# A change to a kernel

A Trainium2 kernel in Tile for eight cores. Each change is traced through the code before it is run; then its result is given, and at the end why.

## The inputs

From the reference program:

~~~python
kernel_name = 'mk_adaln_d1_jaxref_r8_c41acb'
~~~

The reference program's inputs, by name, type and shape, before any split over the cores:

~~~text
L0_attn_x: bfloat16 [16, 256, 128]
L0_attn_Wk: bfloat16 [128, 128]
L0_attn_Wq: bfloat16 [128, 128]
L0_attn_Wv: bfloat16 [128, 128]
L0_ffn_gate_w: bfloat16 [64, 128]
L0_ffn_gate_bias: bfloat16 [64]
L0_ffn_eg_w: bfloat16 [64, 64, 128]
L0_ffn_eu_w: bfloat16 [64, 64, 128]
L0_ffn_ed_w: bfloat16 [64, 128, 64]
L0_ffn_sg_w: bfloat16 [128, 128]
L0_ffn_su_w: bfloat16 [128, 128]
L0_ffn_sd_w: bfloat16 [128, 128]
L0_c: bfloat16 [16, 128]
L0_wmod: bfloat16 [128, 768]
~~~

## The kernel

This version passes the check below.

~~~python
import concourse.bass as bass
from concourse import mybir
BF = mybir.dt.bfloat16
F32 = mybir.dt.float32
I32 = mybir.dt.int32
ALU = mybir.AluOpType
ACT = mybir.ActivationFunctionType
AX = mybir.AxisListType
ET = mybir.EngineType
RG = [list(range(8))]
STATIC_PAIRS = 12
DIRECT_PAIRS = 2
def input_shard_spec():
    eight = ("core_a", "core_b", "hbm")
    return {
        "L0_attn_x": (eight, None, None),
        "L0_c": (eight, None),
        "L0_ffn_eg_w": (eight, None, None),
        "L0_ffn_eu_w": (eight, None, None),
        "L0_ffn_ed_w": (eight, None, None),
    }
def kernel(tc, ins, outs):
    nc = tc.nc
    with (
        nc.allow_low_precision("bf16 matmul operands"),
        nc.allow_non_contiguous_dma("small strided loads"),
        tc.tile_pool(name="const", bufs=1) as cp,
        tc.tile_pool(name="w", bufs=1) as wp,
        tc.tile_pool(name="act", bufs=1) as ap,
        tc.tile_pool(name="work", bufs=3) as kp,
        tc.tile_pool(name="ps", bufs=2, space=bass.MemoryType.PSUM) as ps,
        tc.manual_schedule(),
    ):
        body(tc, nc, ins, outs, cp, wp, ap, kp, ps)
def body(tc, nc, ins, outs, cp, wp, ap, kp, ps):
    every = wp.tile([128, 64, 2, 64], BF, name="every")
    everyd = wp.tile([64, 64, 128], BF, name="everyd")
    oall = [ap.tile([128, 8, 2, 128], BF, name=f"oall{b}") for b in range(2)]
    with tc.collective(replica_groups=RG, shared_outs=[every[:], everyd[:], oall[0][:], oall[1][:]], sems=4) as cc:
        program(tc, nc, ins, outs, cp, wp, ap, kp, ps, cc, every, everyd, oall)
def program(tc, nc, ins, outs, cp, wp, ap, kp, ps, cc, every, everyd, oall):
    out = outs[0]
    x = ins["L0_attn_x"]
    sm_scale = 128.0 ** -0.5
    V, S, P, T, G = nc.vector, nc.scalar, nc.sync, nc.tensor, nc.gpsimd
    def tp():
        return ps.tile([128, 4, 128], BF, tag="tp", name="tp")
    def mm(tag="mm", bufs=2):
        return ps.tile([128, 512], F32, tag=tag, name=tag, bufs=bufs)
    def warm(n, tag="mm2"):
        scratch = mm(tag)
        for _ in range(n):
            T.matmul(scratch[:], lhsT=ident[:], rhs=wmod[:, 0:512], start=True, stop=True)
    xb = ap.tile([128, 4, 128], BF, name="xb")
    wqk = cp.tile([128, 2, 128], BF, name="wqk")
    wv = cp.tile([128, 128], BF, name="wv")
    cT = cp.tile([128, 2], BF, name="cT")
    wmod = cp.tile([128, 768], BF, name="wmod")
    egn = wp.tile([128, 4, 128], BF, name="egn")
    eun = wp.tile([128, 4, 128], BF, name="eun")
    edn = wp.tile([128, 8, 64], BF, name="edn")
    edp = wp.tile([128, 8, 64], BF, name="edp")
    shn = cp.tile([128, 3, 128], BF, name="shn")
    gwn = cp.tile([64, 128], BF, name="gwn")
    gbias = cp.tile([128, 64], BF, name="gbias")
    edv = ins["L0_ffn_ed_w"][:, :, :].rearrange("e h i -> h e i")
    P.dma_start(out=xb[:, 0:2, :], in_=x[0].rearrange("(p h) d -> p h d", h=2))
    S.dma_start(out=cT[:], in_=ins["L0_c"][:, :].rearrange("b d -> d b"))
    P.dma_start(out=xb[:, 2:4, :], in_=x[1].rearrange("(p h) d -> p h d", h=2))
    S.dma_start(out=wmod[:], in_=ins["L0_wmod"][:, :])
    P.dma_start(out=wqk[:, 0, :], in_=ins["L0_attn_Wq"][:, :])
    P.dma_start(out=wqk[:, 1, :], in_=ins["L0_attn_Wk"][:, :])
    P.dma_start(out=egn[:], in_=ins["L0_ffn_eg_w"][:, :, :].flatten_outer_dims().rearrange("(p q) h -> p q h", q=4))
    P.dma_start(out=eun[:], in_=ins["L0_ffn_eu_w"][:, :, :].flatten_outer_dims().rearrange("(p q) h -> p q h", q=4))
    P.dma_start(out=edn[:], in_=edv)
    P.dma_start(out=gwn[:], in_=ins["L0_ffn_gate_w"][:, :])
    P.dma_start(out=wv[:], in_=ins["L0_attn_Wv"][:, :])
    P.dma_start(out=gbias[:], in_=ins["L0_ffn_gate_bias"][:].unsqueeze(0).to_broadcast([128, 64]))
    P.dma_start(out=shn[:, 0, :], in_=ins["L0_ffn_sg_w"][:, :])
    P.dma_start(out=shn[:, 1, :], in_=ins["L0_ffn_su_w"][:, :])
    P.dma_start(out=shn[:, 2, :], in_=ins["L0_ffn_sd_w"][:, :])
    S.preload_act_table_set("natural_log_exp_and_others")
    ident = cp.tile([128, 128], BF, name="ident")
    identf = cp.tile([128, 128], F32, name="identf")
    cent = cp.tile([128, 128], F32, name="cent")
    mask = cp.tile([128, 128], BF, name="mask")
    eps = cp.tile([128, 1], F32, name="eps")
    tri = cp.tile([64, 64], BF, name="tri")
    onesb = cp.tile([128, 1], BF, name="onesb")
    evec = cp.tile([64, 1], BF, name="evec")
    iotas = cp.tile([64, 64], F32, name="iotas")
    PT = ap.tile([128, 2, 2, 256], BF, name="PT")
    Va = ap.tile([128, 4, 130], BF, name="Va")
    eall = wp.tile([64, 64, 64], BF, name="eall")
    eallf = eall[:].rearrange("e s i -> e (s i)")
    G.memset(eps[:], 1e-5)
    G.memset(ident[:], 0.0)
    G.affine_select(out=ident[:], in_=ident[:], compare_op=ALU.not_equal, fill=1.0, base=0, pattern=[[-1, 128]], channel_multiplier=1)
    G.memset(mask[:], 0.0)
    G.affine_select(out=mask[:], in_=mask[:], compare_op=ALU.is_ge, fill=-1e30, base=0, pattern=[[-1, 128]], channel_multiplier=1)
    G.memset(PT[:, :, 1, 0:128], 0.0)
    G.memset(Va[:, :, 128:130], 1.0)
    G.memset(cent[:], -1.0 / 128.0)
    G.affine_select(out=cent[:], in_=cent[:], compare_op=ALU.not_equal, fill=127.0 / 128.0, base=0, pattern=[[-1, 128]], channel_multiplier=1)
    G.tensor_copy(identf[:], ident[:])
    G.memset(onesb[:], 1.0)
    G.memset(tri[:], 0.0)
    G.affine_select(out=tri[:], in_=tri[:], compare_op=ALU.is_ge, fill=1.0, base=0, pattern=[[-1, 64]], channel_multiplier=1)
    G.affine_select(out=tri[:], in_=tri[:], compare_op=ALU.not_equal, fill=-64.0, base=0, pattern=[[-1, 64]], channel_multiplier=1)
    G.iota(iotas[:], pattern=[[1, 64]], base=-64, channel_multiplier=0, allow_small_or_imprecise_dtypes=True)
    G.iota(evec[:], pattern=[[0, 1]], base=0, channel_multiplier=1, allow_small_or_imprecise_dtypes=True)
    for q in range(2):
        G.tensor_copy(eall[:, 24 * q:24 + 40 * q, :], ident[0:64, 24 * q:24 + 40 * q].unsqueeze(2).to_broadcast([64, 24 + 16 * q, 64]))
        if q == 0:
            G.tensor_copy(edp[:].rearrange("h e (q p) -> h e q p", q=4), edn[:].rearrange("h e (p q) -> h e q p", q=4))
    def rstd(mv, b, rs):
        s = slice(2 * b, 2 * b + 2)
        S.activation(out=rs[:, s], in_=mv[:, s, 1], func=ACT.Ln, bias=eps[:])
        S.activation(out=rs[:, s], in_=rs[:, s], func=ACT.Exp, scale=-0.5)
    st1 = ap.tile([128, 4, 6], F32, name="st1")
    mv1 = ap.tile([128, 4, 2], F32, name="mv1")
    rs1 = ap.tile([128, 4], F32, name="rs1")
    nm1 = ap.tile([128, 4], F32, name="nm1")
    xn = ap.tile([128, 4, 128], BF, name="xn")
    th = cp.tile([128, 2], F32, name="th")
    sc2 = cp.tile([128, 2], F32, name="sc2")
    sres = cp.tile([128, 2], F32, name="sres")
    scT = cp.tile([128, 3, 2], BF, name="scT")
    wqkT = cp.tile([128, 2, 128], BF, name="wqkT")
    amat = cp.tile([128, 128], BF, name="amat")
    hT = ap.tile([128, 512], BF, name="hT")
    def normalize(j):
        V.tensor_scalar(out=xn[:, j, :], in0=xb[:, j, :], scalar1=mv1[:, j, 0:1], scalar2=rs1[:, j:j + 1], op0=ALU.subtract, op1=ALU.mult)
    S.activation(out=th[:], in_=cT[:], func=ACT.Exp, scale=-1.0)
    V.bn_stats(out=st1[:, 0, :], in_=xb[:, 0, :])
    V.bn_stats(out=st1[:, 1, :], in_=xb[:, 1, :])
    V.bn_aggr(out=mv1[:, 0, :], in_=st1[:, 0, :])
    V.bn_aggr(out=mv1[:, 1, :], in_=st1[:, 1, :])
    rstd(mv1, 0, rs1)
    V.bn_stats(out=st1[:, 2, :], in_=xb[:, 2, :])
    V.tensor_scalar(out=th[:], in0=th[:], scalar1=1.0, scalar2=None, op0=ALU.add)
    V.bn_stats(out=st1[:, 3, :], in_=xb[:, 3, :])
    V.reciprocal(sc2[:], th[:])
    V.bn_aggr(out=mv1[:, 2, :], in_=st1[:, 2, :])
    V.bn_aggr(out=mv1[:, 3, :], in_=st1[:, 3, :])
    V.tensor_tensor(out=sres[:], in0=sc2[:], in1=cT[:], op=ALU.mult)
    rstd(mv1, 1, rs1)
    normalize(0)
    V.tensor_copy(scT[:, 0, :], sres[:])
    normalize(1)
    V.tensor_tensor(out=sres[:], in0=sres[:], in1=scT[:, 0, :], op=ALU.subtract)
    V.scalar_tensor_tensor(out=nm1[:, 3:4], in0=mv1[:, 3:4, 0], scalar=-1.0, in1=rs1[:, 3:4], op0=ALU.mult, op1=ALU.mult)
    V.tensor_copy(scT[:, 1, :], sres[:])
    normalize(2)
    V.tensor_tensor(out=sres[:], in0=sres[:], in1=scT[:, 1, :], op=ALU.subtract)
    pwt = tp()
    T.transpose(pwt[:, 0, :], wqk[:, 0, :], ident[:])
    T.transpose(pwt[:, 1, :], wqk[:, 1, :], ident[:])
    S.copy(wqkT[:], pwt[:, 0:2, :])
    S.activation(out=xn[:, 3, :], in_=xb[:, 3, :], func=ACT.Identity, scale=rs1[:, 3:4], bias=nm1[:, 3:4])
    px = ps.tile([128, 4, 128], BF, tag="pf", name="px")
    px1 = ps.tile([128, 4, 128], BF, tag="pf", name="px1")
    for j in range(2):
        T.transpose(px[:, j, :], xn[:, j, :], ident[:])
    pm = mm()
    for k, j in enumerate((0, 1, 3, 4)):
        for q in range(2):
            T.matmul(pm[:, 2 * k:2 * k + 2], lhsT=wmod[:, 128 * j:128 * j + 128], rhs=scT[:, q, :], start=q == 0, stop=q == 1)
    modT = cp.tile([128, 4, 2], F32, name="modT")
    pmv = pm[:, 0:8].rearrange("d (j b) -> d j b", j=4)
    V.tensor_copy(modT[:, 0::2, :], pmv[:, 0::2, :])
    V.tensor_scalar(out=modT[:, 1::2, :], in0=pmv[:, 1::2, :], scalar1=1.0, scalar2=None, op0=ALU.add)
    V.tensor_copy(scT[:, 2, :], sres[:])
    pa = mm()
    T.matmul(pa[:, 0:128], lhsT=wqkT[:, 0, :], rhs=wqkT[:, 1, :], start=True, stop=True)
    S.activation(out=amat[:], in_=pa[:, 0:128], func=ACT.Copy, scale=sm_scale)
    for j in range(2):
        T.transpose(px1[:, j, :], xn[:, 2 + j, :], ident[:])
    V.tensor_scalar(out=hT[:, 0:256].rearrange("d (p h) -> d h p", h=2), in0=px[:, 0:2, :],
                    scalar1=modT[:, 1, 0:1], scalar2=modT[:, 0, 0:1], op0=ALU.mult, op1=ALU.add)
    S.activation(out=hT[:, 256:512].rearrange("d (p h) -> d h p", h=2), in_=px1[:, 0:2, :], func=ACT.Identity,
                 scale=modT[:, 1, 1:2], bias=modT[:, 0, 1:2])
    gates = cp.tile([128, 2, 256], F32, name="gates")
    gsg = cp.tile([128, 2, 256], F32, name="gsg")
    gabs = cp.tile([128, 2, 256], F32, name="gabs")
    def gate_rows(g):
        pg = mm()
        w = wmod[:, 128 * (2 + 3 * g):128 * (3 + 3 * g)]
        for b in range(2):
            for q in range(3):
                T.matmul(pg[:, 128 * b:128 * b + 128], lhsT=scT[:, q, b:b + 1].to_broadcast([128, 128]), rhs=w, start=q == 0, stop=q == 2)
        V.tensor_scalar(out=gsg[:, g, :], in0=pg[:, 0:256], scalar1=0.0, scalar2=0.5, op0=ALU.is_ge, op1=ALU.subtract)
        S.activation(out=gabs[:, g, :], in_=pg[:, 0:256], func=ACT.Abs, scale=2.0)
    def gate_clamp(g, eng):
        if eng is V:
            V.scalar_tensor_tensor(out=gates[:, g, :], in0=gabs[:, g, :], scalar=0.5, in1=gsg[:, g, :], op0=ALU.max, op1=ALU.mult)
        else:
            G.tensor_scalar(out=gabs[:, g, :], in0=gabs[:, g, :], scalar1=0.5, scalar2=None, op0=ALU.max)
            G.tensor_tensor(out=gates[:, g, :], in0=gabs[:, g, :], in1=gsg[:, g, :], op=ALU.mult)
    mine = wp.tile([128, 8, 2, 64], BF, name="mine")
    mined = wp.tile([64, 8, 128], BF, name="mined")
    pw = {}
    def up_turn(w):
        pw[w] = pt = tp()
        src = (egn, eun)[w]
        for q in range(4):
            T.transpose(pt[:, q, :], src[:, q, :], ident[:])
    def up_copy(w, eng):
        o = mine[:, :, w, :].rearrange("h e (q p) -> h q e p", q=4)
        i = pw[w][:, :, :].rearrange("h q (e p) -> h q e p", e=8)
        (V.tensor_copy if eng is V else S.copy)(o, i)
    def down_turn():
        pw["d"] = pt = tp()
        for k in range(4):
            T.transpose(pt[:, k, :], edp[:, 2 * k:2 * k + 2, :].rearrange("h e i -> h (e i)"), ident[:])
    def down_copy(g):
        V.tensor_copy(mined[:, g::2, :], pw["d"][64 * g:64 * g + 64, :, :])
    def gather_weights():
        cc.remote_dma_broadcast_einops(every[:].rearrange("p (r e) w i -> p r (e w i)", r=8), mine[:].rearrange("p e w i -> p (e w i)"), remote_sem=cc.sems[0], repeat="R p f -> S p R f")
        cc.remote_dma_broadcast_einops(everyd[:].rearrange("p (r e) h -> p r (e h)", r=8), mined[:].rearrange("p e h -> p (e h)"), remote_sem=cc.sems[1], repeat="R p f -> S p R f")
    GT = ap.tile([128, 512], BF, name="GT")
    mx = ap.tile([128, 4], F32, name="mx")
    Pm = ap.tile([128, 2, 384], BF, name="Pm")
    x1 = ap.tile([128, 4, 128], F32, name="x1")
    rsm = ap.tile([128, 4], F32, name="rsm")
    pS = {}
    pV = {}
    pO = {}
    def proj(b):
        t0 = 256 * b
        pG = mm("mm2", 2)
        T.matmul(pG[:, 0:256], lhsT=amat[:], rhs=hT[:, t0:t0 + 256], start=True, stop=True)
        S.copy(GT[:, t0:t0 + 256], pG[:, 0:256])
    def value(b):
        t0 = 256 * b
        pV[b] = p = mm()
        for k in range(2):
            T.matmul(p[:, 128 * k:128 * k + 128], lhsT=hT[:, t0 + 128 * k:t0 + 128 * k + 128], rhs=wv[:], start=True, stop=True)
    def value_copy(b):
        V.tensor_tensor(out=Va[:, 2 * b:2 * b + 2, 0:128], in0=pV[b][:, 0:256].rearrange("t (h d) -> t h d", h=2),
                        in1=gates[:, 0, 128 * b:128 * b + 128].unsqueeze(1).to_broadcast([128, 2, 128]), op=ALU.mult)
    def score(b):
        t0 = 256 * b
        tag = ("pf", "mm2")[b]
        s = pS[b, 0] = mm(tag, 2)
        T.matmul(s[:, 0:128], lhsT=ident[:], rhs=mask[:], start=True, stop=False)
        T.matmul(s[:, 0:128], lhsT=GT[:, t0:t0 + 128], rhs=hT[:, t0:t0 + 128], start=False, stop=True)
        s = pS[b, 1] = mm(tag, 2)
        T.matmul(s[:, 0:256], lhsT=GT[:, t0 + 128:t0 + 256], rhs=hT[:, t0:t0 + 256], start=True, stop=False)
        T.matmul(s[:, 128:256], lhsT=ident[:], rhs=mask[:], start=False, stop=True)
    def rowmax(b, i):
        j = 2 * b + i
        V.tensor_reduce(out=mx[:, j:j + 1], in_=pS[b, i][:, 0:128 + 128 * i], axis=AX.X, op=ALU.max, negate=True)
        S.activation(out=Pm[:, b, 128 * i:128 + 256 * i], in_=pS[b, i][:, 0:128 + 128 * i], func=ACT.Exp, bias=mx[:, j:j + 1])
    def turn(b):
        pt = tp()
        for k in range(3):
            T.transpose(pt[:, k, :], Pm[:, b, 128 * k:128 * k + 128], ident[:])
        S.copy(PT[:, b, 0, :], pt[:, 0:2, :].rearrange("m k n -> m (k n)"))
        S.copy(PT[:, b, 1, 128:256], pt[:, 2, :])
    def attend(b):
        for h in range(2):
            po = pO[b, h] = mm("pf", 2)
            for k in range(2):
                T.matmul(po[:, 0:129], lhsT=PT[:, b, k, h::2], rhs=Va[:, 2 * b + k, 0:129], start=k == 0, stop=k == 1)
    def residual(b):
        for h in range(2):
            V.reciprocal(rsm[:, 2 * b + h:2 * b + h + 1], pO[b, h][:, 128:129])
        for h in range(2):
            j = 2 * b + h
            V.scalar_tensor_tensor(out=x1[:, j, :], in0=pO[b, h][:, 0:128], scalar=rsm[:, j:j + 1], in1=xb[:, j, :], op0=ALU.mult, op1=ALU.add)
    biasb = cp.tile([128, 64], F32, name="biasb")
    gwT = cp.tile([128, 64], F32, name="gwT")
    gwb = cp.tile([128, 2, 64], F32, name="gwb")
    gwc = cp.tile([128, 2, 64], F32, name="gwc")
    lc = cp.tile([128, 2, 64], F32, name="lc")
    shT = cp.tile([128, 3, 128], BF, name="shT")
    def router_turn():
        pt = tp()
        T.transpose(pt[:, 0, 0:64], gwn[:], ident[0:64, 0:64])
        S.copy(gwT[:], pt[:, 0, 0:64])
        for b in range(2):
            G.tensor_scalar(out=gwb[:, b, :], in0=gwT[:], scalar1=modT[:, 3, b:b + 1], scalar2=None, op0=ALU.mult)
    def router_weights():
        pc = mm()
        T.matmul(pc[:, 0:128], lhsT=cent[:], rhs=gwb[:].rearrange("d b e -> d (b e)"), start=True, stop=True)
        for b in range(2):
            T.matmul(pc[:, 128 + 64 * b:192 + 64 * b], lhsT=modT[:, 2, b:b + 1].to_broadcast([128, 128]), rhs=gwT[:], start=True, stop=True)
        S.copy(gwc[:].rearrange("d b e -> d (b e)"), pc[:, 0:128])
        S.copy(lc[:].rearrange("d b e -> d (b e)"), pc[:, 128:256])
    st2 = ap.tile([128, 4, 6], F32, name="st2")
    mv2 = ap.tile([128, 4, 2], F32, name="mv2")
    rs2 = ap.tile([128, 4], F32, name="rs2")
    xn2 = ap.tile([128, 4, 128], BF, name="xn2")
    x1T = ap.tile([128, 512], F32, name="x1T")
    h2 = ap.tile([128, 512], BF, name="h2")
    lg = ap.tile([128, 4, 64], F32, name="lg")
    sg = ap.tile([128, 4, 64], F32, name="sg")
    pX = {}
    pL = {}
    def stats2(b):
        for j in (2 * b, 2 * b + 1):
            V.bn_stats(out=st2[:, j, :], in_=x1[:, j, :])
        for j in (2 * b, 2 * b + 1):
            V.bn_aggr(out=mv2[:, j, :], in_=st2[:, j, :])
        rstd(mv2, b, rs2)
    def x1_turn(b):
        pX[b] = p = mm()
        for j in range(2):
            T.transpose(p[:, 128 * j:128 * j + 128], x1[:, 2 * b + j, :], identf[:])
        S.copy(x1T[:, 256 * b:256 * b + 256], p[:, 0:256])
    def logits(b):
        pL[b] = p = mm("mm2", 2)
        for j in range(2):
            t = 2 * b + j
            T.matmul(p[:, 64 * j:64 * j + 64], lhsT=x1T[:, 128 * t:128 * t + 128], rhs=gwc[:, b, :], start=True, stop=True)
    def scale_logits(b):
        for j in (2 * b, 2 * b + 1):
            V.scalar_tensor_tensor(out=lg[:, j, :], in0=pL[b][:, 64 * (j % 2):64 * (j % 2) + 64], scalar=rs2[:, j:j + 1], in1=lc[:, b, :],
                                   op0=ALU.mult, op1=ALU.add)
        q = slice(2 * b, 2 * b + 2)
        S.activation(out=sg[:, q, :], in_=lg[:, q, :], func=ACT.Exp, scale=-1.0)
        S.activation(out=sg[:, q, :], in_=sg[:, q, :], func=ACT.Ln, bias=1.0)
        S.activation(out=sg[:, q, :], in_=sg[:, q, :], func=ACT.Exp, scale=-1.0)
    def norm2(b):
        for j in (2 * b, 2 * b + 1):
            G.tensor_scalar(out=xn2[:, j, :], in0=x1[:, j, :], scalar1=mv2[:, j, 0:1], scalar2=rs2[:, j:j + 1], op0=ALU.subtract, op1=ALU.mult)
    def norm2_turn(b):
        pt = tp()
        for j in range(2):
            T.transpose(pt[:, j, :], xn2[:, 2 * b + j, :], ident[:])
        S.activation(out=h2[:, 256 * b:256 * b + 256], in_=pt[:, 0:2, :].rearrange("d j t -> d (j t)"), func=ACT.Identity,
                     scale=modT[:, 3, b:b + 1], bias=modT[:, 2, b:b + 1])
    score2 = ap.tile([128, 4, 64], F32, name="score2")
    gmx = ap.tile([128, 4, 8], F32, name="gmx")
    gs = ap.tile([128, 4, 8], F32, name="gs")
    gm = ap.tile([128, 4, 8], F32, name="gm")
    ms = ap.tile([128, 4, 64], F32, name="ms")
    top = ap.tile([128, 4, 8], F32, name="top")
    ws = ap.tile([128, 4], F32, name="ws")
    rw = ap.tile([128, 4], F32, name="rw")
    sel = ap.tile([128, 4, 64], F32, name="sel")
    comb = ap.tile([128, 4, 64], BF, name="comb")
    def route(b):
        q = slice(2 * b, 2 * b + 2)
        js = (2 * b, 2 * b + 1)
        yield V.tensor_tensor(out=score2[:, q, :], in0=sg[:, q, :], in1=biasb[:].unsqueeze(1).to_broadcast([128, 2, 64]), op=ALU.add)
        yield V.tensor_reduce(out=gmx[:, q, :].rearrange("t j g -> t (j g)"), in_=score2[:, q, :].rearrange("t j (g e) -> t (j g) e", g=8),
                              axis=AX.X, op=ALU.max)
        for j in js:
            V.max(out=gs[:, j, :], in_=gmx[:, j, :])
        yield
        yield V.tensor_tensor(out=gm[:, q, :], in0=gmx[:, q, :], in1=gs[:, q, 3:4].to_broadcast([128, 2, 8]), op=ALU.is_ge)
        yield V.tensor_tensor(out=ms[:, q, :].rearrange("t j (g e) -> t (j g) e", g=8),
                              in0=score2[:, q, :].rearrange("t j (g e) -> t (j g) e", g=8),
                              in1=gm[:, q, :].rearrange("t j g -> t (j g)").unsqueeze(2).to_broadcast([128, 16, 8]), op=ALU.mult)
        for j in js:
            V.max(out=top[:, j, :], in_=ms[:, j, :])
        yield
        for j in js:
            V.scalar_tensor_tensor(out=sel[:, j, :], in0=ms[:, j, :], scalar=top[:, j, 5:6], in1=ms[:, j, :], op0=ALU.is_ge, op1=ALU.mult,
                                   accum_out=ws[:, j:j + 1])
        yield
        yield V.tensor_scalar(out=ws[:, q], in0=ws[:, q], scalar1=1e-8, scalar2=None, op0=ALU.add)
        yield V.reciprocal(rw[:, q], ws[:, q])
        yield V.tensor_tensor(out=comb[:, q, :], in0=sel[:, q, :], in1=rw[:, q].unsqueeze(2).to_broadcast([128, 2, 64]), op=ALU.mult)
    gate_rows(0)
    gate_clamp(0, V)
    proj(0)
    proj(1)
    up_turn(0)
    up_copy(0, V)
    score(0)
    rowmax(0, 0)
    rowmax(0, 1)
    up_turn(1)
    up_copy(1, V)
    score(1)
    value(0)
    value(1)
    value_copy(0)
    down_turn()
    turn(0)
    down_copy(0)
    rowmax(1, 0)
    rowmax(1, 1)
    down_copy(1)
    gather_weights()
    router_turn()
    attend(0)
    turn(1)
    value_copy(1)
    residual(0)
    router_weights()
    x1_turn(0)
    attend(1)
    stats2(0)
    residual(1)
    norm2(0)
    logits(0)
    warm(4, "pf")
    x1_turn(1)
    stats2(1)
    norm2(1)
    scale_logits(0)
    logits(1)
    warm(4, "pf")
    norm2_turn(0)
    V.tensor_copy(biasb[:], gbias[:])
    scale_logits(1)
    norm2_turn(1)
    gate_rows(1)
    warm(10, "pf")
    r0, r1 = route(0), route(1)
    next(r0)
    next(r0)
    gens = [r0, r1]
    while gens:
        for g in list(gens):
            if g is r1 and next(g, "end") == "end":
                gens.remove(g)
            elif g is r0 and next(g, "end") == "end":
                gens.remove(g)
    S.preload_act_table_set("silu_and_others")
    psh = tp()
    for k in range(3):
        T.transpose(psh[:, k, :], shn[:, k, :], ident[:])
    S.copy(shT[:], psh[:, 0:3, :])
    hsh = ap.tile([128, 512], BF, name="hsh")
    ush = ap.tile([128, 512], BF, name="ush")
    ssh = ap.tile([128, 512], BF, name="ssh")
    pF = [mm("pf", 2), mm("pf", 2)]
    def shared():
        pg = ps.tile([128, 512], F32, tag="tp", name="pg")
        T.matmul(pg[:], lhsT=shT[:, 0, :], rhs=h2[:], start=True, stop=True)
        pu = mm("mm2", 2)
        T.matmul(pu[:], lhsT=shT[:, 1, :], rhs=h2[:], start=True, stop=True)
        S.activation(out=ssh[:], in_=pg[:], func=ACT.Silu)
        S.copy(ush[:], pu[:])
        G.tensor_tensor(out=hsh[:], in0=ssh[:], in1=ush[:], op=ALU.mult)
    def shared_down():
        for j in range(4):
            T.matmul(pF[j // 2][:, 128 * (j % 2):128 * (j % 2) + 128], lhsT=hsh[:, 128 * j:128 * j + 128], rhs=shT[:, 2, :],
                     start=j % 2 == 0, stop=False, skip_group_check=True)
    shared()
    warm(2, "mm")
    pk = mm()
    flags = sel[:].bitcast(BF).rearrange("t j (e w) -> t j e w", w=2)
    for j in range(4):
        T.matmul(pk[0:64, 0:1], lhsT=flags[:, j, :, 1], rhs=onesb[:], start=j == 0, stop=j == 3)
    actb = ap.tile([64, 1], BF, name="actb")
    V.tensor_scalar(out=actb[:], in0=pk[0:64, 0:1], scalar1=0.0, scalar2=None, op0=ALU.is_gt)
    warm(2, "mm2")
    pq = mm()
    T.matmul(pq[0:64, 0:1], lhsT=tri[:], rhs=actb[:], start=True, stop=True)
    T.matmul(pq[0:1, 65:66], lhsT=actb[:], rhs=onesb[0:64, :], start=True, stop=True)
    slot = ap.tile([64, 64], BF, name="slot")
    V.tensor_scalar(out=slot[:], in0=iotas[:], scalar1=pq[0:64, 0:1], scalar2=None, op0=ALU.is_equal)
    warm(2, "mm2")
    pi = mm()
    T.matmul(pi[0:1, 0:64], lhsT=evec[:], rhs=slot[:], start=True, stop=True)
    idx = ap.tile([1, 64], I32, name="idx")
    cnt = ap.tile([1, 1], I32, name="cnt")
    V.tensor_copy(idx[:], pi[0:1, 0:64])
    V.tensor_copy(cnt[:], pq[0:1, 65:66])
    warm(2, "mm2")
    pt = tp()
    for j in range(4):
        T.transpose(pt[0:64, j, :], comb[:, j, :], ident[:])
    combT = ap.tile([64, 512], BF, name="combT")
    V.tensor_copy(combT[:], pt[0:64, :, :].rearrange("e j t -> e (j t)"))
    combC = ap.tile([64, 512], BF, name="combC")
    def compact():
        pc = mm()
        T.matmul(pc[0:64, :], lhsT=slot[:], rhs=combT[:], start=True, stop=True)
        S.copy(combC[:], pc[0:64, :])
    why = "slot numbers come from a product with iota 0..63"
    def copy_weights(gw, dw, vals, eng=None):
        for k in range(2):
            e = vals[k]
            G.tensor_copy(gw[:, :, 64 * k:64 * k + 64], every[:, bass.ds(e, 1), :, :].rearrange("h o w i -> h (o w) i"))
            (G.tensor_copy if k == 0 or eng is None else S.copy)(dw[64 * k:64 * k + 64, :], everyd[:, bass.ds(e, 1), :].rearrange("p o h -> p (o h)"))
    def front(gw, selw, cb=None):
        pg = ps.tile([128, 512], F32, tag="tp", name="pg")
        T.matmul(pg[:], lhsT=gw[:, 0, :], rhs=h2[:], start=True, stop=True)
        pu = mm("mm2", 2)
        T.matmul(pu[:], lhsT=gw[:, 1, :], rhs=h2[:], start=True, stop=True)
        if cb is None:
            pb = mm()
            T.matmul(pb[:], lhsT=selw, rhs=combC[:], start=True, stop=True)
        s = kp.tile([128, 512], BF, tag="s", name="s")
        S.activation(out=s[:], in_=pg[:], func=ACT.Silu)
        if cb is None:
            cbt = kp.tile([128, 512], BF, tag="cb", name="cb")
            S.copy(cbt[:], pb[:])
            cb = cbt[:]
        hp = kp.tile([128, 512], BF, tag="hp", name="hp")
        V.tensor_tensor(out=hp[:], in0=s[:], in1=pu[:], op=ALU.mult)
        hq = kp.tile([128, 512], BF, tag="hq", name="hq")
        V.tensor_tensor(out=hq[:], in0=hp[:], in1=cb, op=ALU.mult)
        return hq
    def back(hq, dw, last):
        for j in range(4):
            T.matmul(pF[j // 2][:, 128 * (j % 2):128 * (j % 2) + 128], lhsT=hq[:, 128 * j:128 * j + 128], rhs=dw[:],
                     start=False, stop=last, skip_group_check=True)
    cc.wait_inc(cc.sems[0], 16, acquire=[every[:]])
    cc.wait_inc(cc.sems[1], 16, acquire=[everyd[:]])
    _, ev = nc.values_load_multi_w_load_instructions(idx[0:1, 0:2 * STATIC_PAIRS], engines=[ET.Pool], min_val=0, max_val=63,
                                                     skip_runtime_bounds_check_because=why)
    shared_down()
    compact()
    warm(4, "mm2")
    cbx = ap.tile([128, STATIC_PAIRS, 512], BF, name="cbx")
    for p in range(DIRECT_PAIRS, STATIC_PAIRS):
        for k in range(2):
            P.dma_start(out=cbx[64 * k:64 * k + 64, p, :], in_=combC[2 * p + k:2 * p + k + 1, :].unsqueeze(1).to_broadcast([1, 64, 512]))
    pend = []
    for p in range(STATIC_PAIRS):
        gw = kp.tile([128, 2, 128], BF, tag="gw", name="gw", bufs=STATIC_PAIRS)
        dw = kp.tile([128, 128], BF, tag="dw", name="dw", bufs=STATIC_PAIRS)
        copy_weights(gw, dw, ev[2 * p:2 * p + 2])
        hq = front(gw, eallf[:, 128 * p:128 * p + 128], cbx[:, p, :] if p >= DIRECT_PAIRS else None)
        pend.append((hq, dw))
        if p >= 2:
            back(*pend[p - 2], False)
    gate_clamp(1, G)
    back(*pend[-2], False)
    back(*pend[-1], False)
    n = nc.values_load(cnt[0:1, 0:1], min_val=0, max_val=64, skip_runtime_bounds_check_because="a count of 64 flags")
    with tc.If(n > 2 * STATIC_PAIRS):
        with tc.For_i(2 * STATIC_PAIRS, n, 2) as i:
            _, ev2 = nc.values_load_multi_w_load_instructions(idx[0:1, bass.ds(i, 2)], engines=[ET.Pool], min_val=0, max_val=63,
                                                              skip_runtime_bounds_check_because=why)
            gw = kp.tile([128, 2, 128], BF, tag="gw", name="gw", bufs=STATIC_PAIRS)
            dw = kp.tile([128, 128], BF, tag="dw", name="dw", bufs=STATIC_PAIRS)
            copy_weights(gw, dw, ev2)
            hq = front(gw, eallf[:, bass.ds(64 * i, 128)])
            back(hq, dw, False)
    ob = [ap.tile([128, 2, 128], BF, name=f"ob{b}") for b in range(2)]
    ov = out[:, :, :].rearrange("(r b) (p h) d -> b p r (h d)", r=8, h=2)
    for b in range(2):
        t = kp.tile([128, 256], F32, tag="ot", name="ot")
        V.tensor_tensor(out=t[:], in0=pF[b][:, 0:256], in1=gates[:, 1, :].rearrange("p (b d) -> p b d", b=2)[:, b:b + 1, :].to_broadcast([128, 2, 128]), op=ALU.mult)
        V.tensor_tensor(out=ob[b][:], in0=t[:].rearrange("p (h d) -> p h d", h=2), in1=x1[:, 2 * b:2 * b + 2, :], op=ALU.add)
        cc.remote_dma_broadcast_einops(oall[b][:].rearrange("p r h d -> p r (h d)"), ob[b][:].rearrange("p h d -> p (h d)"),
                                       remote_sem=cc.sems[2 + b], repeat="R p f -> S p R f")
    for b in range(2):
        cc.wait_inc(cc.sems[2 + b], 16, acquire=[oall[b][:]])
        (P, S)[b].dma_start(out=ov[b], in_=oall[b][:].rearrange("p r h d -> p r (h d)"))
~~~

## The check

Each version is built for the chip and then run in the instruction-level simulator with its race detector on. The run must end, and the outputs must be finite and agree with the reference within bounds. A version can fail by a data race, a semaphore race, a deadlock, NaN or inf, wrong values, a read of memory that it has not written, or a refusal by the build. The simulator fills memory that was never written with NaN and refuses most reads of bytes that still belong to an earlier tile. Tile gives a tile its slot at its first write; tiles of one tag take their slots in the order in which the code first writes them, while other ready work may be reordered; a deadlock over slots is found when the kernel is built. The race detector takes semaphore waits and drains, with what follows from them, as order. Queue order serves between TensorE's matmuls and transposes, except in the row-tile case below; on another engine it does not order a compute instruction's write after an earlier compute instruction's read, whatever the distance. It also counts as data races, when nothing orders them, two engines on one PSUM bank and 32-partition quadrant, reads included; two matmuls from different row tiles of one tiling mode into one bank and quadrant; and two Pool instructions in which different Q7 cores both read or both write the same 16 partitions, the cores being counted from each operand's start partition. A wait on an engine's compute instruction covers its earlier compute instructions. Most reads of SBUF or PSUM bytes last written under another tensor's name are refused, padding included.

## Change 1, to the kernel above

~~~diff
--- before.py
+++ after.py
@@ -9,7 +9,7 @@
 ET = mybir.EngineType
 RG = [list(range(8))]
 STATIC_PAIRS = 12
-DIRECT_PAIRS = 2
+DIRECT_PAIRS = 4
 def input_shard_spec():
     eight = ("core_a", "core_b", "hbm")
     return {
@@ -91,8 +91,6 @@
     iotas = cp.tile([64, 64], F32, name="iotas")
     PT = ap.tile([128, 2, 2, 256], BF, name="PT")
     Va = ap.tile([128, 4, 130], BF, name="Va")
-    eall = wp.tile([64, 64, 64], BF, name="eall")
-    eallf = eall[:].rearrange("e s i -> e (s i)")
     G.memset(eps[:], 1e-5)
     G.memset(ident[:], 0.0)
     G.affine_select(out=ident[:], in_=ident[:], compare_op=ALU.not_equal, fill=1.0, base=0, pattern=[[-1, 128]], channel_multiplier=1)
@@ -109,10 +107,7 @@
     G.affine_select(out=tri[:], in_=tri[:], compare_op=ALU.not_equal, fill=-64.0, base=0, pattern=[[-1, 64]], channel_multiplier=1)
     G.iota(iotas[:], pattern=[[1, 64]], base=-64, channel_multiplier=0, allow_small_or_imprecise_dtypes=True)
     G.iota(evec[:], pattern=[[0, 1]], base=0, channel_multiplier=1, allow_small_or_imprecise_dtypes=True)
-    for q in range(2):
-        G.tensor_copy(eall[:, 24 * q:24 + 40 * q, :], ident[0:64, 24 * q:24 + 40 * q].unsqueeze(2).to_broadcast([64, 24 + 16 * q, 64]))
-        if q == 0:
-            G.tensor_copy(edp[:].rearrange("h e (q p) -> h e q p", q=4), edn[:].rearrange("h e (p q) -> h e q p", q=4))
+    G.tensor_copy(edp[:].rearrange("h e (q p) -> h e q p", q=4), edn[:].rearrange("h e (p q) -> h e q p", q=4))
     def rstd(mv, b, rs):
         s = slice(2 * b, 2 * b + 2)
         S.activation(out=rs[:, s], in_=mv[:, s, 1], func=ACT.Ln, bias=eps[:])
@@ -189,12 +184,13 @@
         for b in range(2):
             for q in range(3):
                 T.matmul(pg[:, 128 * b:128 * b + 128], lhsT=scT[:, q, b:b + 1].to_broadcast([128, 128]), rhs=w, start=q == 0, stop=q == 2)
-        V.tensor_scalar(out=gsg[:, g, :], in0=pg[:, 0:256], scalar1=0.0, scalar2=0.5, op0=ALU.is_ge, op1=ALU.subtract)
         S.activation(out=gabs[:, g, :], in_=pg[:, 0:256], func=ACT.Abs, scale=2.0)
-    def gate_clamp(g, eng):
-        if eng is V:
+        if g == 0:
+            V.tensor_scalar(out=gsg[:, g, :], in0=pg[:, 0:256], scalar1=0.0, scalar2=0.5, op0=ALU.is_ge, op1=ALU.subtract)
             V.scalar_tensor_tensor(out=gates[:, g, :], in0=gabs[:, g, :], scalar=0.5, in1=gsg[:, g, :], op0=ALU.max, op1=ALU.mult)
         else:
+            S.copy(gsg[:, g, :], pg[:, 0:256])
+            G.tensor_scalar(out=gsg[:, g, :], in0=gsg[:, g, :], scalar1=0.0, scalar2=0.5, op0=ALU.is_ge, op1=ALU.subtract)
             G.tensor_scalar(out=gabs[:, g, :], in0=gabs[:, g, :], scalar1=0.5, scalar2=None, op0=ALU.max)
             G.tensor_tensor(out=gates[:, g, :], in0=gabs[:, g, :], in1=gsg[:, g, :], op=ALU.mult)
     mine = wp.tile([128, 8, 2, 64], BF, name="mine")
@@ -365,7 +361,6 @@
         yield V.reciprocal(rw[:, q], ws[:, q])
         yield V.tensor_tensor(out=comb[:, q, :], in0=sel[:, q, :], in1=rw[:, q].unsqueeze(2).to_broadcast([128, 2, 64]), op=ALU.mult)
     gate_rows(0)
-    gate_clamp(0, V)
     proj(0)
     proj(1)
     up_turn(0)
@@ -398,29 +393,25 @@
     residual(1)
     norm2(0)
     logits(0)
-    warm(4, "pf")
     x1_turn(1)
     stats2(1)
     norm2(1)
     scale_logits(0)
     logits(1)
-    warm(4, "pf")
-    norm2_turn(0)
     V.tensor_copy(biasb[:], gbias[:])
     scale_logits(1)
+    norm2_turn(0)
     norm2_turn(1)
     gate_rows(1)
-    warm(10, "pf")
+    warm(8, "pf")
     r0, r1 = route(0), route(1)
-    next(r0)
-    next(r0)
-    gens = [r0, r1]
-    while gens:
-        for g in list(gens):
-            if g is r1 and next(g, "end") == "end":
-                gens.remove(g)
-            elif g is r0 and next(g, "end") == "end":
-                gens.remove(g)
+    for _ in range(2):
+        next(r0)
+    for _ in range(6):
+        next(r1)
+        next(r0, None)
+    for _ in r0:
+        pass
     S.preload_act_table_set("silu_and_others")
     psh = tp()
     for k in range(3):
@@ -443,89 +434,98 @@
             T.matmul(pF[j // 2][:, 128 * (j % 2):128 * (j % 2) + 128], lhsT=hsh[:, 128 * j:128 * j + 128], rhs=shT[:, 2, :],
                      start=j % 2 == 0, stop=False, skip_group_check=True)
     shared()
-    warm(2, "mm")
+    flags = sel[:].bitcast(BF).rearrange("t j (e w) -> t j e w", w=2)
+    actb = ap.tile([64, 1], BF, name="actb")
+    slot = ap.tile([64, 64], BF, name="slot")
+    idx = ap.tile([1, 64], I32, name="idx")
+    cnt = ap.tile([1, 1], I32, name="cnt")
+    combT = ap.tile([64, 512], BF, name="combT")
+    combC = ap.tile([64, 512], BF, name="combC")
+    sw = ap.tile([64, DIRECT_PAIRS, 128], BF, name="sw")
     pk = mm()
-    flags = sel[:].bitcast(BF).rearrange("t j (e w) -> t j e w", w=2)
     for j in range(4):
         T.matmul(pk[0:64, 0:1], lhsT=flags[:, j, :, 1], rhs=onesb[:], start=j == 0, stop=j == 3)
-    actb = ap.tile([64, 1], BF, name="actb")
     V.tensor_scalar(out=actb[:], in0=pk[0:64, 0:1], scalar1=0.0, scalar2=None, op0=ALU.is_gt)
-    warm(2, "mm2")
+    next(r1)
+    warm(1)
     pq = mm()
     T.matmul(pq[0:64, 0:1], lhsT=tri[:], rhs=actb[:], start=True, stop=True)
     T.matmul(pq[0:1, 65:66], lhsT=actb[:], rhs=onesb[0:64, :], start=True, stop=True)
-    slot = ap.tile([64, 64], BF, name="slot")
+    warm(1)
+    next(r1)
     V.tensor_scalar(out=slot[:], in0=iotas[:], scalar1=pq[0:64, 0:1], scalar2=None, op0=ALU.is_equal)
-    warm(2, "mm2")
+    next(r1)
     pi = mm()
     T.matmul(pi[0:1, 0:64], lhsT=evec[:], rhs=slot[:], start=True, stop=True)
-    idx = ap.tile([1, 64], I32, name="idx")
-    cnt = ap.tile([1, 1], I32, name="cnt")
     V.tensor_copy(idx[:], pi[0:1, 0:64])
-    V.tensor_copy(cnt[:], pq[0:1, 65:66])
-    warm(2, "mm2")
     pt = tp()
     for j in range(4):
         T.transpose(pt[0:64, j, :], comb[:, j, :], ident[:])
-    combT = ap.tile([64, 512], BF, name="combT")
     V.tensor_copy(combT[:], pt[0:64, :, :].rearrange("e j t -> e (j t)"))
-    combC = ap.tile([64, 512], BF, name="combC")
+    for p in range(DIRECT_PAIRS):
+        V.tensor_copy(sw[:, p, :].rearrange("e (k i) -> e k i", k=2), slot[:, 2 * p:2 * p + 2].unsqueeze(2).to_broadcast([64, 2, 64]))
+    V.tensor_copy(cnt[:], pq[0:1, 65:66])
     def compact():
-        pc = mm()
+        pc = mm("mm2")
         T.matmul(pc[0:64, :], lhsT=slot[:], rhs=combT[:], start=True, stop=True)
         S.copy(combC[:], pc[0:64, :])
     why = "slot numbers come from a product with iota 0..63"
-    def copy_weights(gw, dw, vals, eng=None):
+    def copy_weights(gw, dw, vals, spread=True):
         for k in range(2):
-            e = vals[k]
-            G.tensor_copy(gw[:, :, 64 * k:64 * k + 64], every[:, bass.ds(e, 1), :, :].rearrange("h o w i -> h (o w) i"))
-            (G.tensor_copy if k == 0 or eng is None else S.copy)(dw[64 * k:64 * k + 64, :], everyd[:, bass.ds(e, 1), :].rearrange("p o h -> p (o h)"))
-    def front(gw, selw, cb=None):
+            G.tensor_copy(gw[:, :, 64 * k:64 * k + 64], every[:, bass.ds(vals[k], 1), :, :].rearrange("h o w i -> h (o w) i"))
+        for k in range(2):
+            (S.copy if spread and k else G.tensor_copy)(dw[64 * k:64 * k + 64, :], everyd[:, bass.ds(vals[k], 1), :].rearrange("p o h -> p (o h)"))
+    def front(gw, selw, cb=None, evac=False):
         pg = ps.tile([128, 512], F32, tag="tp", name="pg")
         T.matmul(pg[:], lhsT=gw[:, 0, :], rhs=h2[:], start=True, stop=True)
         pu = mm("mm2", 2)
         T.matmul(pu[:], lhsT=gw[:, 1, :], rhs=h2[:], start=True, stop=True)
         if cb is None:
             pb = mm()
-            T.matmul(pb[:], lhsT=selw, rhs=combC[:], start=True, stop=True)
+            T.matmul(pb[:], lhsT=selw, rhs=combT[:], start=True, stop=True)
         s = kp.tile([128, 512], BF, tag="s", name="s")
         S.activation(out=s[:], in_=pg[:], func=ACT.Silu)
+        u = pu
+        if evac:
+            u = kp.tile([128, 512], BF, tag="u", name="u")
+            S.copy(u[:], pu[:])
         if cb is None:
             cbt = kp.tile([128, 512], BF, tag="cb", name="cb")
             S.copy(cbt[:], pb[:])
             cb = cbt[:]
         hp = kp.tile([128, 512], BF, tag="hp", name="hp")
-        V.tensor_tensor(out=hp[:], in0=s[:], in1=pu[:], op=ALU.mult)
+        V.tensor_tensor(out=hp[:], in0=s[:], in1=u[:], op=ALU.mult)
+        return hp, cb
+    def weigh(hp, cb):
         hq = kp.tile([128, 512], BF, tag="hq", name="hq")
         V.tensor_tensor(out=hq[:], in0=hp[:], in1=cb, op=ALU.mult)
         return hq
-    def back(hq, dw, last):
+    def back(hq, dw):
         for j in range(4):
             T.matmul(pF[j // 2][:, 128 * (j % 2):128 * (j % 2) + 128], lhsT=hq[:, 128 * j:128 * j + 128], rhs=dw[:],
-                     start=False, stop=last, skip_group_check=True)
+                     start=False, stop=False, skip_group_check=True)
     cc.wait_inc(cc.sems[0], 16, acquire=[every[:]])
     cc.wait_inc(cc.sems[1], 16, acquire=[everyd[:]])
-    _, ev = nc.values_load_multi_w_load_instructions(idx[0:1, 0:2 * STATIC_PAIRS], engines=[ET.Pool], min_val=0, max_val=63,
+    _, ev = nc.values_load_multi_w_load_instructions(idx[0:1, 0:2 * STATIC_PAIRS], engines=[ET.Pool, ET.Activation], min_val=0, max_val=63,
                                                      skip_runtime_bounds_check_because=why)
     shared_down()
     compact()
-    warm(4, "mm2")
     cbx = ap.tile([128, STATIC_PAIRS, 512], BF, name="cbx")
     for p in range(DIRECT_PAIRS, STATIC_PAIRS):
         for k in range(2):
             P.dma_start(out=cbx[64 * k:64 * k + 64, p, :], in_=combC[2 * p + k:2 * p + k + 1, :].unsqueeze(1).to_broadcast([1, 64, 512]))
-    pend = []
-    for p in range(STATIC_PAIRS):
-        gw = kp.tile([128, 2, 128], BF, tag="gw", name="gw", bufs=STATIC_PAIRS)
-        dw = kp.tile([128, 128], BF, tag="dw", name="dw", bufs=STATIC_PAIRS)
-        copy_weights(gw, dw, ev[2 * p:2 * p + 2])
-        hq = front(gw, eallf[:, 128 * p:128 * p + 128], cbx[:, p, :] if p >= DIRECT_PAIRS else None)
-        pend.append((hq, dw))
+    fr, hq, dws = {}, {}, {}
+    for p in range(STATIC_PAIRS + 2):
+        if p < STATIC_PAIRS:
+            gw = kp.tile([128, 2, 128], BF, tag="gw", name="gw", bufs=STATIC_PAIRS)
+            dws[p] = kp.tile([128, 128], BF, tag="dw", name="dw", bufs=STATIC_PAIRS)
+            copy_weights(gw, dws[p], ev[2 * p:2 * p + 2])
+            direct = p < DIRECT_PAIRS
+            fr[p] = front(gw, sw[:, p, :] if direct else None, None if direct else cbx[:, p, :], not direct and p % 3 == 0)
+        if 1 <= p <= STATIC_PAIRS:
+            hq[p - 1] = weigh(*fr[p - 1])
         if p >= 2:
-            back(*pend[p - 2], False)
-    gate_clamp(1, G)
-    back(*pend[-2], False)
-    back(*pend[-1], False)
+            back(hq[p - 2], dws[p - 2])
     n = nc.values_load(cnt[0:1, 0:1], min_val=0, max_val=64, skip_runtime_bounds_check_because="a count of 64 flags")
     with tc.If(n > 2 * STATIC_PAIRS):
         with tc.For_i(2 * STATIC_PAIRS, n, 2) as i:
@@ -533,9 +533,10 @@
                                                               skip_runtime_bounds_check_because=why)
             gw = kp.tile([128, 2, 128], BF, tag="gw", name="gw", bufs=STATIC_PAIRS)
             dw = kp.tile([128, 128], BF, tag="dw", name="dw", bufs=STATIC_PAIRS)
-            copy_weights(gw, dw, ev2)
-            hq = front(gw, eallf[:, bass.ds(64 * i, 128)])
-            back(hq, dw, False)
+            copy_weights(gw, dw, ev2, False)
+            sx = kp.tile([64, 128], BF, tag="sx", name="sx")
+            V.tensor_copy(sx[:].rearrange("e (k i) -> e k i", k=2), slot[:, bass.ds(i, 2)].unsqueeze(2).to_broadcast([64, 2, 64]))
+            back(weigh(*front(gw, sx[:])), dw)
     ob = [ap.tile([128, 2, 128], BF, name=f"ob{b}") for b in range(2)]
     ov = out[:, :, :].rearrange("(r b) (p h) d -> b p r (h d)", r=8, h=2)
     for b in range(2):
~~~

### Trace

1. The diff, hunk by hunk.
- `DIRECT_PAIRS` goes from 2 to 4.
- `eall` and `eallf` leave pool `w`, with their two Pool copies; the single `edp` copy stays.
- `gate_clamp` is folded into `gate_rows`. For g=1, `S.copy` evacuates `pg` to `gsg`, then three Pool operations finish the gate.
- Several warm-ups go, `norm2_turn(0)` moves, and `warm(8, "pf")` replaces `warm(10, "pf")`.
- The `route` driver becomes counted `next` calls, and three more `next(r1)` calls come after `shared()`.
- New tiles: `sw` [64,4,128], tag `u`, tag `sx`. `compact` moves to tag `mm2`.
- `copy_weights` puts the second `dw` half on ScalarE; indices are loaded on Pool and Activation.
- `front` is split into `front` and `weigh`, direct pairs use `combT`, and the pair loop runs 14 trips.
- The dynamic loop builds `sx` from `slot`.

2. `eall` removal. Its readers were `eallf[:, 128 * p:...]` and the dynamic slice; both now use `sw` and `sx`. No printed use of `eallf` remains. `edp` is written whole before `down_turn` reads it. Closed.

3. `gate_rows`. For g=0, `gabs` is written by ScalarE and `gsg` by VectorE, both before `scalar_tensor_tensor` reads them. Both read the bank of `pg`; Tile serializes any same-bank pair of two engines within a tensor. For g=1, only ScalarE reads PSUM, and Pool reads the SBUF tiles `gsg` and `gabs`, so the Trainium skill's PSUM page, which bars GpSimd from PSUM, is kept. `gates[:, 1, :]` is written long before the output multiply. Closed.

4. Moved `norm2_turn(0)`. It reads `xn2[:, 0:2]`, written by `norm2(0)` earlier, and `modT`. `h2` is written before `shared()`. Closed.

5. Does the new route driver issue everything that `route` contains? The yields in the body are: (1) `score2`, (2) `gmx`, (3) both `V.max` into `gs`, (4) `gm`, (5) `ms`, (6) both `V.max` into `top`, (7) both `sel` with `accum_out=ws`, (8) `ws` add, (9) `rw` reciprocal, (10) `comb`. Each `next` runs the work and stops at its yield, so ten calls are needed to issue all ten.

6. Run for r0. `for _ in range(2)` issues items 1 and 2. The loop of six calls `next(r0, None)` six times: items 3 to 8. `for _ in r0` issues 9 and 10. So `sel[:, 0:2, :]` and `comb[:, 0:2, :]` are written.

7. Run for r1. Trip 0 issues item 1, trip 3 issues `gm`, and trip 5 issues item 6, `top[:, 2]` and `top[:, 3]`. The loop then ends. Item 7, the only writer of `sel[:, 2, :]` and `sel[:, 3, :]`, has not been traced.

8. What is traced next? After `shared()` comes `pk = mm()` with `for j in range(4): T.matmul(pk[0:64, 0:1], lhsT=flags[:, j, :, 1], rhs=onesb[:], ...)`. `flags` is a bitcast view of `sel`. Trips j=0 and 1 read written data; trips j=2 and 3 read `sel[:, 2:4, :]`. The first extra `next(r1)` stands after `V.tensor_scalar(out=actb[:] ...)`, which itself reads `pk`. Could scheduling place the `sel` write first? Dependencies follow the traced order, so a write traced after the read is a write-after-read, not a producer; and `manual_schedule()` is on. Nothing else writes that half of `sel`: the tile is in `ap` with `bufs=1` and has no memset. The read meets never-written bytes.

9. The three later calls, in order: item 7 after `actb`, item 8 after `pq`, item 9 after `slot`. That totals 9 of 10. Item 10, `comb[:, 2:4, :]`, is never issued, since no further `next(r1)` appears. Yet `T.transpose(pt[0:64, j, :], comb[:, j, :], ident[:])` runs for j=2 and 3. So a second read also meets bytes no instruction ever writes, on every schedule.

10. Effect of the first read. If the read went through, the upper 16 bits of the NaN fill would feed a matmul whose four products accumulate in `pk[0:64, 0:1]`, so the expert counts would be spoilt as well. Whether the simulator reports the unwritten read itself or the resulting NaN is not shown by the code; the origin is the unwritten read.

11. PSUM slots. Tags `tp`, `mm`, `mm2` and `pf` with two buffers each make 8 banks, the full 16 KiB. In the tail, tag `mm` takes `pk`, `pq`, `pi`. `pi` reuses the `pk` slot after `actb` has read it. `pq` is still needed by `cnt`, traced before the next `mm` tile, `pb` in `front`. No slot cycle.

12. `sw` and `sx`. `sw[:, p, :]` seen as [64,2,64] takes `slot[:, 2p:2p+2]` broadcast, p=3 reading columns 6 and 7. As lhsT [64,128] against `combT` [64,512] it gives [128,512], one bank. For the dynamic loop, i=24 reads columns 24 and 25, and `sx` then multiplies `combT`. Shapes agree and the writers precede the readers.

13. `copy_weights`. ScalarE writes `dw[64:128, :]` from `everyd` at `vals[1]`; the static index load now includes `ET.Activation`. The dynamic call passes `False`, so only Pool uses `ev2`, loaded for Pool. Both are legal SBUF operands.

14. Pair loop. p=0: front only. p=1: front 1, `weigh` 0. p=6: front 6 with `evac` true (6 % 3 == 0), `weigh` 5, `back` 4. p=12: `weigh` 11, `back` 10. p=13: `back` 11. Live `hp` and `cb` tiles number at most two against three buffers. All twelve backs accumulate into `pF` after `shared_down`. Closed.

15. Weighing. The gate, slot, index and pipeline edits hold up. The route driver does not: six trips leave r1 one item short of `sel` before `flags` is read, and the total leaves `comb` for batch 1 unissued. Both are certain, and the `sel` read is met first. The forecast is a read of never-written memory, with NaN downstream as the nearest alternative report.

Verdict before the run: it reads memory that it has not written, or goes out of bounds (chance of passing: 3 in 100).

### Result

The version read memory that it had not written, or went out of bounds.

~~~text
concourse.bass_interp.WorkerFailure: Worker process crashed during simulation: 1 (exit code 1), 2 (exit code 1), 3 (exit code 1), 4 (exit code 1), 5 (exit code 1), 6 (exit code 1), 7 (exit code 1), 8 (exit code 1)
Worker 1 raised RuntimeError: Attempt to read data for sbuf tensor sel_281 (id: 78) accessed memory that's uninitialized
(The other workers' errors are in this exception's `raised`, and on stderr.)
~~~

## Trying a fix

Step 7 of the trace found this fault, and step 9 its second half. The `sel_281` of worker 1's message is the tile `sel`, whose half `sel[:, 2:4, :]` has no writer before `flags` is read. One more trip in `for _ in range(6):` supplies item 7 in time and also moves item 10 onto the third later `next(r1)`.

~~~diff
--- before.py
+++ after.py
@@ -408,5 +408,5 @@
     for _ in range(2):
         next(r0)
-    for _ in range(6):
+    for _ in range(7):
         next(r1)
         next(r0, None)
~~~

Seven trips give r1 items 1 to 7 before `flags` is read, and the three later calls give items 8, 9 and 10, so `comb[:, 2:4, :]` is written before its transposes. For r0, 2 + 7 calls leave item 10 to the closing loop. No tile or slot is added. The remaining risk is a second fault in the tail, never reached before, such as the ScalarE copies at loaded indices; steps 11 to 14 make it small. Chance of passing: 89 in 100.

The patched version passed the check.

The run confirms that the patched version passes, so the two halves of the fault are closed together; it was not run on a chip. The patch cures the fault: both `sel` and `comb` of the second batch now get their writers. It gives up no part of the change, since three steps of `r1` still stand between the later vector instructions. The code shows no other driver of `route` to mend.

## Why change 1 failed

The rule that decides the case is the simulator's refusal of a read of memory never written, as the check states it; the missing producer comes from the code. Before the change the loop `while gens:` ran both generators until each returned "end", so every step was issued ahead of the first reader, whatever the number of yields. A chip would be harmed, by the code: it would count experts from leftover bytes and weight the second batch with a `comb` half that is never computed. That was not run.

The trace in hindsight. Steps 5 to 9 decided it, and they hold. Step 9's second fault is absent from the patched version, where 7 + 3 = 10 calls reach the last step. Step 10 left open whether the unwritten read or a later NaN would be reported; the result settles it as the unwritten read. The remark in step 8 that `manual_schedule()` is on leans on behaviour not described, but the traced order alone carries the finding. The pass of the patched version agrees with the closings in steps 2 to 4 and 11 to 14 for the simulator only. Whether the count `n` in that run exceeded 24, so that the dynamic loop of steps 12 and 13 was executed, is not shown.

To carry over. When a generator that issues instructions is driven by counted `next` calls, count its yields against the calls. Check that the step writing each tile is issued before that tile's first reader, and that the last step is issued at all.
